# Graph message passing with summed edges, residual update and layer norm

A Trainium2 kernel in raw Bass, and a series of changes to it. Each change is traced through the code, then its result is given.

`TensorE` first forms the per-node product `Y`, to which `VectorE` adds the message bias. Edges are then handled in chunks of eight 128-edge tiles: `TensorE` transposes and multiplies edge features into `p_messages`, `VectorE` adds the gathered, row-copied or one-hot-picked node rows (the bias in the first five chunks, whose node rows `TensorE` multiplies), and `ScalarE` applies the rectifier. `TensorE` multiplies the messages by a one-hot of destinations into a 72-column window, which `VectorE` adds into `XZ` at a run-time start, or into all windows in turn when some chunk's destinations spread too far. A last phase multiplies `XZ` by the update weights, adds the residual and normalises each row. Each engine runs its own program, and explicit semaphore counts order them over three slots of most chunk buffers.

## The inputs

The reference program's inputs, by name, type and shape:

~~~text
x: float32 [6250, 64]
src: int32 [200000]
dst: int32 [200000]
edge_attr_64: float32 [200000, 64]
L0_gnn_M_W: float32 [64, 128]
L0_gnn_M_b: float32 [64]
L0_gnn_U_W: float32 [64, 128]
L0_gnn_U_b: float32 [64]
~~~

## The kernel

This version passes the check below. Parts that the changes do not touch are left out, as marked.

~~~python
import numpy as np
import concourse.bass as bass
from concourse import mybir
from contextlib import ExitStack
def gnn_residual_layernorm_kernel(
    nc: bass.Bass,
    x: bass.AP,
    src: bass.AP,
    dst: bass.AP,
    edge_attr: bass.AP,
    M_W: bass.AP,
    M_b: bass.AP,
    U_W: bass.AP,
    U_b: bass.AP,
    out: bass.AP,
):
    fp32 = mybir.dt.float32
    bf16 = mybir.dt.bfloat16
    i32 = mybir.dt.int32
    i16 = mybir.dt.int16
    ALU = mybir.AluOpType
    ACT = mybir.ActivationFunctionType
    AX = mybir.AxisListType
    P = 128
    N, D = x.shape
    NE = src.shape[0]
    TILES = 8
    PAIRS = TILES // 2
    CHUNK = TILES * P
    NC = NE // CHUNK
    TAIL = NE - NC * CHUNK
    TW = TAIL // P
    TP = TAIL - TW * P
    TT = TW + 1
    TQ = -(-TT // 2)
    W = 128
    NW = -(-N // W)
    NFULL = N // W
    NLAST = N - NFULL * W
    WIN = 72
    NWIN = -(-N // WIN)
    assert N <= 32767 and P == 128
    X = 5
    RT = 6
    RUN = RT * P
    G = 6
    SLOTS = 3
    FB = 8
    XB = 4
    X_FIRST = NFULL // 2 // FB * FB
    LAG = 2
    EPS = 1e-5
    NB = NC - P
    NB0 = NB // 16 * 16
    assert 0 < TP and TT <= TILES and 0 < NB < P
    def picked_tiles(c):
        if not X <= c < NC:
            return []
        return [TILES - 2, TILES - 1] if c % 3 == 0 or c % 72 == 4 else [TILES - 1]
    ROWS_TILE = TILES - 2
    ROWS_EVERY = 9
    ROWS_AT_ONCE = 16
    row_chunks = [c for c in range(2 * ROWS_EVERY + 1, NC, ROWS_EVERY) if ROWS_TILE not in picked_tiles(c)]
    row_steps = {row_chunks[t] - s: (t, P - s * ROWS_AT_ONCE - ROWS_AT_ONCE)
                 for t in range(len(row_chunks)) for s in range(-(-P // ROWS_AT_ONCE))}
    assert ROWS_EVERY * ROWS_AT_ONCE >= P and len(row_chunks) == len(range(2 * ROWS_EVERY + 1, NC, ROWS_EVERY))
    def gathered_tiles(c):
        if c == NC:
            return list(range(TT))
        return [j for j in range(TILES)
                if j not in picked_tiles(c) and not (c in row_chunks and j == ROWS_TILE)]
    picks = [(c, j) for c in range(NC + 1) for j in picked_tiles(c)]
    picks_of = {c: [k for k, (d, j) in enumerate(picks) if d == c] for c in range(NC + 3)}
    def gathered_by(c):
        return 16 * sum(len(gathered_tiles(d)) for d in range(c % G, c + 1, G))
    def loaded_by(c):
        return sum(16 if d < X else 32 for d in range(c % SLOTS, c + 1, SLOTS))
    edge_whole = edge_attr[0:X * CHUNK, :].rearrange("(c p j) d -> c p (j d)", p=P, j=TILES)
    edge_rows = edge_attr[0:NC * CHUNK, :].rearrange("(c e) d -> c e d", e=CHUNK)
    edge_runs = edge_rows[:, 0:RUN, :].rearrange("c (p j) d -> c p (j d)", p=P)
    edge_ones = edge_rows[:, RUN:CHUNK, :].rearrange("c (t e) d -> c e t d", e=P)
    def first_chunks(edge_values):
        return edge_values[0:X * CHUNK].rearrange("(c p j) -> p c j", p=P, j=TILES)
    def chunk_rows(edge_values):
        return edge_values[0:NC * CHUNK].rearrange("(c n) -> c n", n=CHUNK)
    T0, T1 = NC * CHUNK, NC * CHUNK + TW * P
    def tail_parts(edge_values):
        return (edge_values[T0:T1].rearrange("(p j) -> p j", p=P),
                edge_values[T1:NE].rearrange("(p j) -> p j", p=TP))
    edge_tail = (edge_attr[T0:T1, :].rearrange("(p j) d -> p (j d)", p=P), edge_attr[T1:NE, :])
# ... lines 91 to 95 left out
    with ctx:
        def sb(name, shape, dt=fp32):
            return ctx.enter_context(nc.sbuf_tensor(name, shape, dt))
        def pb(name):
            return ctx.enter_context(nc.psum_tensor(name, [P, 512], fp32))
        Y_rows = nc.dram_tensor("Y_rows", [N, D], fp32, kind="Internal").ap()
        Y_blocks = Y_rows[0:NFULL * W, :].rearrange("(b p) d -> p b d", p=W)
        def sem(name):
            return ctx.enter_context(nc.semaphore(name))
        src_first = sb("src_first", [P, X, TILES], i32)
        dst_first = sb("dst_first", [P, X, TILES], i32)
        src_all = sb("src_all", [P, NC, TILES], i32)
        dst_all = sb("dst_all", [P, NC, TILES])
        src_last = sb("src_last", [P, TT], i32)
        dst_last = sb("dst_last", [P, TT], i32)
        gathered = [sb(f"gathered{u}", [P, TILES * D]) for u in range(G)]
        row_sources = sb("row_sources", [len(row_chunks), P], i32)
        row_tile = [sb(f"row_tile{u}", [P, D]) for u in range(2)]
        edges = [sb(f"edges{u}", [P, TILES * D]) for u in range(SLOTS)]
        edges_T = [sb(f"edges_T{u}", [P, PAIRS * P]) for u in range(SLOTS)]
        x_rows_T = sb("x_rows_T", [P, PAIRS * P])
        messages = [sb(f"messages{u}", [P, TILES * D]) for u in range(SLOTS)]
        onehot = [sb(f"onehot{u}", [P, TILES, WIN]) for u in range(SLOTS)]
        onehot_src = [sb(f"onehot_src{u}", [P, NW, P], bf16) for u in range(SLOTS)]
        src_spread = [sb(f"src_spread{u}", [P, 2 * P], i32) for u in range(SLOTS)]
        match = [sb(f"match{u}", [P, 2 * P], i16) for u in range(2)]
        XZ = sb("XZ", [P, NW * W + W])
        x_pairs_T = sb("x_pairs_T", [P, -(-NW // 2) * W])
        xb = sb("xb", [P, NW, D])
        Y = sb("Y", [P, NW, D])
# ... lines 126 to 131 left out
        ident = sb("ident", [P, P])
        count = sb("count", [P, WIN], i32)
        window_start = sb("window_start", [P, NWIN])
        window_start_i = sb("window_start_i", [P, NWIN], i32)
        block_start_i = sb("block_start_i", [P, NW], i32)
        ones = sb("ones", [1, P])
# ... lines 138 to 144 left out
        src_rows = [onehot_src[1][:, 8 * h:8 * h + 16, :].rearrange("p b e -> p (b e)").bitcast(i32)
                    for h in (0, 2)]
        dst_rows = [XZ[:, h * CHUNK:(h + 1) * CHUNK].bitcast(i32) for h in range(2)]
        src_float = [onehot_src[0][:, 16 * h:16 * h + 16, :].rearrange("p b e -> p (b e)").bitcast(fp32)
                     for h in range(2)]
# ... lines 150 to 157 left out
        base_i = sb("base_i", [1, 2 * P], i32)
        base = sb("base", [P, 2 * P])
        widest = sb("widest", [1, 1])
        spread = sb("spread", [1, 1], i32)
        update_T = [onehot[k][0:D, :, :].rearrange("p t w -> p (t w)")[:, 0:XB * W] for k in range(SLOTS)]
        total = sb("total", [P, NW])
        mean = sb("mean", [P, NW])
        var = sb("var", [P, NW])
        std = sb("std", [P, NW])
        eps_col = sb("eps_col", [P, 1])
        p_edges_T = pb("p_edges_T")
        p_messages = [pb(f"p_messages{u}") for u in range(SLOTS)]
        p_dve = pb("p_dve")
        p_bc = pb("p_bc")
        p_pick = [pb(f"p_pick{u}") for u in range(2)]
        p_Y = [p_edges_T, p_bc]
        p_weights = p_bc
        p_spread = p_pick[0]
        p_index = p_pick
        p_x_rows_T = p_pick[1]
        p_update_T = p_messages
        p_update = p_Y
        p_count = p_dve[:, 0:WIN]
        p_match = [p_dve[:, P + u * P:P + (u + 1) * P].bitcast(i32) for u in range(2)]
        p_windows = [p_messages[u][D:P, 0:WIN] for u in range(SLOTS)]
        s_ident = sem("s_ident")
        s_iota = sem("s_iota")
        s_cleared = sem("s_cleared")
        s_eps = sem("s_eps")
        s_w_loaded = sem("s_w_loaded")
        s_bias_loaded = sem("s_bias_loaded")
        s_x_loaded = sem("s_x_loaded")
        s_x_more_loaded = sem("s_x_more_loaded")
        s_x_rest_loaded = sem("s_x_rest_loaded")
        s_src_first_loaded = sem("s_src_first_loaded")
        s_dst_first_loaded = sem("s_dst_first_loaded")
        s_src_rows_loaded = [sem(f"s_src_rows_loaded{h}") for h in range(2)]
        s_dst_rows_loaded = [sem(f"s_dst_rows_loaded{h}") for h in range(2)]
        s_dst_tail_loaded = sem("s_dst_tail_loaded")
        s_src_float = sem("s_src_float")
        s_dst_float = sem("s_dst_float")
        s_index_T = sem("s_index_T")
        s_index_even = sem("s_index_even")
        s_index_odd = sem("s_index_odd")
        s_last_cleared = sem("s_last_cleared")
        s_src_last_loaded = sem("s_src_last_loaded")
        s_dst_last_loaded = sem("s_dst_last_loaded")
        s_w_T = sem("s_w_T")
        s_w_ready = sem("s_w_ready")
        s_x_T = sem("s_x_T")
        s_x_copied = sem("s_x_copied")
        s_XZ = sem("s_XZ")
        s_least = sem("s_least")
        s_least_T = sem("s_least_T")
        s_base_row = sem("s_base_row")
        s_base_spread = sem("s_base_spread")
        s_base = sem("s_base")
        s_base_copied = sem("s_base_copied")
        s_dve = sem("s_dve")
        s_edges_loaded = [sem(f"s_edges_loaded{u}") for u in range(SLOTS)]
        s_gathered = [sem(f"s_gathered{u}") for u in range(G)]
        s_row_sources_loaded = sem("s_row_sources_loaded")
        s_rows_landed = [sem(f"s_rows_landed{u}") for u in range(2)]
        s_rows_copied = sem("s_rows_copied")
        s_edges_T = sem("s_edges_T")
        s_edges_T_copied = sem("s_edges_T_copied")
        s_x_rows_T = sem("s_x_rows_T")
        s_x_rows_T_copied = sem("s_x_rows_T_copied")
        s_rows_added = sem("s_rows_added")
        s_summed = sem("s_summed")
        s_messages = sem("s_messages")
        s_onehot = sem("s_onehot")
        s_chunk_added = sem("s_chunk_added")
        s_window = sem("s_window")
        s_window_added = sem("s_window_added")
        s_src_spread = [sem(f"s_src_spread{u}") for u in range(SLOTS)]
        s_match = sem("s_match")
        s_match_copied = sem("s_match_copied")
        s_onehot_src = sem("s_onehot_src")
        s_picked = sem("s_picked")
        s_pick_summed = sem("s_pick_summed")
        s_block_start = sem("s_block_start")
        s_Y_high = sem("s_Y_high")
        s_Y_rest = sem("s_Y_rest")
        s_Y_middle = sem("s_Y_middle")
        s_Y_low = sem("s_Y_low")
        s_Y_summed = sem("s_Y_summed")
        s_Y = sem("s_Y")
        s_Y_stored = sem("s_Y_stored")
        s_update_T = sem("s_update_T")
        s_update_relu = sem("s_update_relu")
        s_update = sem("s_update")
        s_h = sem("s_h")
        s_mean = sem("s_mean")
        s_centered = sem("s_centered")
        s_squared = sem("s_squared")
        s_var = sem("s_var")
        s_std = sem("s_std")
        s_scale = sem("s_scale")
        s_normed = sem("s_normed")
# ... lines 258 to 261 left out
        y_halves = [slice(0, X_FIRST), slice(X_FIRST, NW)]
        index_batches = [(h, t) for h in range(2) for t in (0, TILES // 2)]
        block = ctx.enter_context(nc.Block())
        @block.sync
        def _(sp):
# ... lines 267 to 278 left out
            def load_edges(c):
# ... lines 280 to 284 left out
                elif c < NC:
                    sp.dma_start(edges[u][:, 0:RT * D], edge_runs[c]).then_inc(s_edges_loaded[u], 16)
                    sp.dma_start(edges[u][:, RT * D:TILES * D].rearrange("p (t d) -> p t d", d=D),
                                 edge_ones[c]).then_inc(s_edges_loaded[u], 16)
                else:
                    sp.dma_start(edges[u][:, 0:TW * D], edge_tail[0]).then_inc(s_edges_loaded[u], 16)
                    sp.dma_start(edges[u][0:TP, TW * D:TT * D], edge_tail[1]).then_inc(s_edges_loaded[u], 16)
# ... lines 292 to 294 left out
            for tail, last, loaded in ((tail_parts(src), src_last, s_src_last_loaded),
                                       (tail_parts(dst), dst_last, s_dst_last_loaded)):
                sp.dma_start(last[:, 0:TW], tail[0]).then_inc(loaded, 16)
                sp.dma_start(last[0:TP, TW:TT], tail[1]).then_inc(loaded, 16)
            for g, (b0, b1) in enumerate(groups):
                sp.wait_ge(s_Y, g + 1)
# ... lines 301 to 308 left out
            def load_rows(t, r0):
                r1, r0 = r0 + ROWS_AT_ONCE, max(r0, 0)
                if t >= 2 and r0 == 0:
                    sp.wait_ge(s_rows_copied, t - 1)
                _, ends = nc.values_load_multi_w_load_instructions(
                    row_sources[t:t + 1, r0:r1], engines=(mybir.EngineType.SP,), min_val=0, max_val=N - 1,
                    skip_runtime_bounds_check_because="the ends of edges are nodes")
                for r, end in zip(range(r0, r1), ends):
                    sp.dma_start(row_tile[t % 2][r:r + 1, :], Y_rows[bass.ds(end, 1), :]).then_inc(s_rows_landed[t % 2], 16)
            for c in range(SLOTS, NC + 1):
                load_edges(c)
# ... lines 320 to 342 left out
            def gather(c, j, index, table, parts=P):
                nc.gpsimd.indirect_dma_start(
                    out=gathered[c % G][0:parts, j * D:(j + 1) * D], out_offset=None, in_=table,
                    in_offset=bass.IndirectOffsetOnAxis(ap=index, axis=0),
                ).then_inc(s_gathered[c % G], 16)
# ... lines 348 to 365 left out
            def apply_to_rows(g, values, op, done):
                b0, b1 = groups[g]
                nc.gpsimd.tensor_tensor(h[:, b0:b1, :], h[:, b0:b1, :],
                                        values[:, b0:b1].unsqueeze(2).to_broadcast([P, b1 - b0, D]),
                                        op).then_inc(done, 1)
# ... lines 371 to 378 left out
        def _(act):
            def load_rows(rows, values, loaded):
                for h0, (b0, n) in enumerate(halves):
                    full = n // 16 * 16
                    act.dma_start(rows[h0][0:full, :], chunk_rows(values)[b0:b0 + full, :]).then_inc(loaded[h0], 16)
                    if full < n:
                        act.dma_start(rows[h0][full:n, :],
                                      chunk_rows(values)[b0 + full:b0 + n, :]).then_inc(loaded[h0], 16)
            load_rows(src_rows, src, s_src_rows_loaded)
            load_rows(dst_rows, dst, s_dst_rows_loaded)
            act.dma_start(dst_tail[:, :], dst_tail_row).then_inc(s_dst_tail_loaded, 16)
            act.dma_start(dst_first[:, :, :], first_chunks(dst)).then_inc(s_dst_first_loaded, 16)
            def spread_src(c):
                q, j = c - X, picked_tiles(c)[0]
                if q >= SLOTS:
                    act.wait_ge(s_match, q - SLOTS + 1)
                act.dma_start(src_spread[q % SLOTS][:, 0:(TILES - j) * P],
                              src_chunks[c][:, j * P:CHUNK].to_broadcast([P, (TILES - j) * P])
                              ).then_inc(s_src_spread[q % SLOTS], 16)
# ... lines 398 to 400 left out
            nc.scalar.activation(std[:, 0:1], eps_col[:, 0:1], ACT.Sqrt)
            def rows_to_float(h0, rows, floats, loaded, done):
                n = halves[h0][1]
                act.wait_ge(loaded[h0], 16 * (1 + (n % 16 > 0)))
                nc.scalar.copy(floats[h0][0:n, :], rows[h0][0:n, :]).then_inc(done, 1)
            def copy_even_index(batch, target):
                h0, t = index_batches[batch % len(index_batches)]
                b0, n = halves[h0]
                act.wait_ge(s_index_T, batch + 1)
                nc.scalar.copy(target[:, b0:b0 + n, t:t + PAIRS].rearrange("p c j -> p j c"),
                               p_index[0][:, 0:PAIRS * n].rearrange("p (j c) -> p j c", j=PAIRS)
                               ).then_inc(s_index_even, 1)
# ... lines 413 to 420 left out
            def copy_block_start(b0, b1):
                nc.scalar.copy(block_start[:, b0:b1, :], block_start_i[:, b0:b1].unsqueeze(2)
                               .to_broadcast([P, b1 - b0, P])).then_inc(s_block_start, 1)
            def copy_high(g):
                b0, b1 = groups[g]
                act.wait_ge(s_Y, g + 1)
                nc.scalar.copy(Y_parts[:, b0:b1, 0:D], Y[:, b0:b1, :]).then_inc(s_Y_high, 1)
            def copy_middle(half):
                act.wait_ge(s_Y_rest, (X_FIRST // FB, len(groups))[half])
                nc.scalar.copy(Y_parts[:, y_halves[half], D:2 * D], sq[:, y_halves[half], :]).then_inc(s_Y_middle, 1)
            for g, (b0, b1) in enumerate(groups):
                act.wait_ge(s_x_T, g + 1)
                pairs, rows = -(-(b1 - b0) // 2), min(b1 - b0, 2) * D
                nc.scalar.copy(x_pairs_T[0:rows, b0 // 2 * W:(b0 // 2 + pairs) * W],
                               p_messages[g % SLOTS][0:rows, 0:pairs * W]).then_inc(s_x_copied, 1)
                if g >= 2:
                    copy_high(g - 2)
            for g in range(len(groups) - 2, len(groups)):
                copy_high(g)
            def copy_edges_T(c):
                pairs = PAIRS if c < NC else TQ
                act.wait_ge(s_edges_T, c + 1)
                nc.scalar.copy(edges_T[c % SLOTS][:, 0:pairs * P], p_edges_T[:, 0:pairs * P]
                               ).then_inc(s_edges_T_copied, 1)
            def copy_x_rows_T(c):
                act.wait_ge(s_x_rows_T, c + 1)
                nc.scalar.copy(x_rows_T[:, :], p_x_rows_T[:, 0:PAIRS * P]).then_inc(s_x_rows_T_copied, 1)
            def match_src(c):
                q, n = c - X, len(picks_of[c]) * P
                act.wait_ge(s_src_spread[q % SLOTS], 16 * (q // SLOTS + 1))
                if q >= 2:
                    act.wait_ge(s_match_copied, q - 1)
                nc.scalar.activation(match[q % 2][:, 0:n], src_spread[q % SLOTS][:, 0:n], ACT.Identity,
                                     bias=minus_node[:, 0:1]).then_inc(s_match, 1)
            def rectify(c):
                pairs = PAIRS if c < NC else TQ
                act.wait_ge(s_rows_added, c + 1)
                nc.scalar.activation(messages[c % SLOTS][:, 0:pairs * P], p_messages[c % SLOTS][:, 0:pairs * P],
                                     ACT.Relu).then_inc(s_messages, 1)
            def copy_rows(c):
                t = row_chunks.index(c)
                act.wait_ge(s_rows_landed[t % 2], 16 * P * (t // 2 + 1))
                nc.scalar.copy(gathered[c % G][:, ROWS_TILE * D:(ROWS_TILE + 1) * D], row_tile[t % 2][:, :]
                               ).then_inc(s_rows_copied, 1)
# ... lines 465 to 490 left out
            def relu_update(k):
                b0, b1 = x_groups[k]
                if k >= SLOTS:
                    act.wait_ge(s_update, k - SLOTS + 1)
                act.wait_ge(s_update_T, k + 1)
                nc.scalar.activation(update_T[k % SLOTS][:, 0:(b1 - b0) * W],
                                     p_update_T[k % SLOTS][0:D, 0:(b1 - b0) * W],
                                     ACT.Relu, bias=u_bias[:, 0:1]).then_inc(s_update_relu, 1)
            def square(g):
                b0, b1 = groups[g]
                act.wait_ge(s_centered, g + 1)
                nc.scalar.activation(sq[:, b0:b1, :], h[:, b0:b1, :], ACT.Square).then_inc(s_squared, 1)
            def root(g):
                b0, b1 = groups[g]
                act.wait_ge(s_var, g + 1)
                nc.scalar.activation(std[:, b0:b1], var[:, b0:b1], ACT.Sqrt, bias=eps_col[:, 0:1],
                                     scale=1.0 / D).then_inc(s_std, 1)
# ... lines 508 to 515 left out
        def _(dve):
            chain = [0]
            def link(ins):
                chain[0] += 1
                ins.then_inc(s_dve, 1)
                dve.wait_ge(s_dve, chain[0])
# ... lines 522 to 537 left out
            def copy_odd_index(batch, target):
                h0, t = index_batches[batch % len(index_batches)]
                b0, n = halves[h0]
                dve.wait_ge(s_index_T, batch + 1)
                nc.vector.tensor_copy(target[:, b0:b0 + n, t:t + PAIRS].rearrange("p c j -> p j c"),
                                      p_index[1][:, 0:PAIRS * n].rearrange("p (j c) -> p j c", j=PAIRS)
                                      ).then_inc(s_index_odd, 1)
            def check_dst(k, n, rows):
                nc.vector.tensor_reduce(least[0:n, k:k + 1], rows, AX.X, ALU.min)
                link(nc.vector.tensor_reduce(most[0:n, k:k + 1], rows, AX.X, ALU.max))
                return nc.vector.tensor_tensor(span[0:n, k:k + 1], most[0:n, k:k + 1], least[0:n, k:k + 1],
                                               ALU.subtract)
            copy_odd_index(1, src_all)
            copy_odd_index(3, src_all)
            for h0, (b0, n) in enumerate(halves):
                dve.wait_ge(s_dst_rows_loaded[h0], 16 * (1 + (n % 16 > 0)))
                check_dst(h0, n, dst_rows[h0][0:n, :])
            dve.wait_ge(s_dst_tail_loaded, 16)
# ... lines 556 to 564 left out
            link(nc.vector.tensor_tensor(widest[:, :], widest[:, :], span[0:1, 2:3], ALU.max))
            nc.vector.tensor_scalar(spread[:, :], widest[:, :], float(WIN), None, ALU.is_ge).then_inc(s_base, 1)
            dve.wait_ge(s_base_spread, 1)
            nc.vector.tensor_copy(base[:, 0:NC + 1], p_bc[:, 0:NC + 1]).then_inc(s_base_copied, 1)
# ... lines 569 to 572 left out
            def first_rest(g):
                b0, b1 = groups[g]
                dve.wait_ge(s_Y_high, g + 1)
                nc.vector.tensor_tensor(sq[:, b0:b1, :], Y[:, b0:b1, :], Y_parts[:, b0:b1, 0:D],
                                        ALU.subtract).then_inc(s_Y_rest, 1)
            def second_rest(half):
                dve.wait_ge(s_Y_middle, half + 1)
                nc.vector.tensor_tensor(Y_parts[:, y_halves[half], 2 * D:3 * D], sq[:, y_halves[half], :],
                                        Y_parts[:, y_halves[half], D:2 * D], ALU.subtract).then_inc(s_Y_low, 1)
            dve.wait_ge(s_bias_loaded, 2 * 16)
            for g, (b0, b1) in enumerate(groups):
                dve.wait_ge(s_Y_summed, g + 1)
                nc.vector.tensor_tensor(Y[:, b0:b1, :],
                                        p_Y[g % 2][:, 0:(b1 - b0) * D].rearrange("p (b d) -> p b d", d=D),
                                        m_bias[:, :, :].to_broadcast([P, b1 - b0, D]), ALU.add).then_inc(s_Y, 1)
                if g >= 2:
                    first_rest(g - 2)
            for g in range(len(groups) - 2, len(groups)):
                first_rest(g)
            nc.vector.memset(XZ[D:P, :], 0.0)
            dve.wait_ge(s_base_copied, 1)
            dve.wait_ge(s_base, 1)
            count_b = p_count.unsqueeze(1).to_broadcast([P, TILES, WIN])
            def ends_of(c):
                return (dst_all[:, c, :], TILES) if c < NC else (dst_last[:, :], TT)
            def compare(c, start):
                nodes, tiles = ends_of(c)
                nc.vector.scalar_tensor_tensor(
                    out=onehot[c % SLOTS][:, 0:tiles, :], in0=count_b[:, 0:tiles, :], scalar=start,
                    in1=nodes.unsqueeze(2).to_broadcast([P, tiles, WIN]),
                    op0=ALU.add, op1=ALU.is_equal).then_inc(s_onehot, 1)
            def sum_pick(k):
                c, j = picks[k]
                dve.wait_ge(s_picked, k + 1)
                nc.vector.tensor_reduce(
                    gathered[c % G][:, j * D:(j + 1) * D],
                    p_pick[k % 2][:, 0:3 * D].rearrange("p (t d) -> p d t", d=D), AX.X, ALU.add
                ).then_inc(s_pick_summed, 1)
            def add_rows(c):
                dve.wait_ge(s_summed, c + 1)
                if c < X:
                    sums = p_messages[c % SLOTS][:, :].rearrange("p (t d) -> p t d", d=D)
                    nc.vector.tensor_tensor(sums, sums, m_bias[:, :, :].to_broadcast([P, TILES, D]),
                                            ALU.add).then_inc(s_rows_added, 1)
                else:
                    cols = (TILES if c < NC else TT) * D
                    dve.wait_ge(s_gathered[c % G], gathered_by(c))
                    if c in row_chunks:
                        dve.wait_ge(s_rows_copied, row_chunks.index(c) + 1)
                    if picks_of[c]:
                        dve.wait_ge(s_pick_summed, picks_of[c][-1] + 1)
                    sums = p_messages[c % SLOTS][:, 0:cols]
                    nc.vector.tensor_tensor(sums, sums, gathered[c % G][:, 0:cols], ALU.add).then_inc(s_rows_added, 1)
            def copy_match(c):
                q, n = c - X, len(picks_of[c]) * D
                dve.wait_ge(s_match, q + 1)
                nc.vector.tensor_scalar(p_match[q % 2][:, 0:n], match[q % 2][:, 0:2 * n].bitcast(i32), 0, None,
                                        ALU.bitwise_or).then_inc(s_match_copied, 1)
                dve.wait_ge(s_match_copied, q + 1)
            def compare_src(c, k):
                q, t = c - X, k - picks_of[c][0]
                if k >= SLOTS:
                    dve.wait_ge(s_picked, k - SLOTS + 1)
                sources = p_match[q % 2][:, t * D:(t + 1) * D].bitcast(i16)
                nc.vector.tensor_tensor(onehot_src[k % SLOTS][:, :, :],
                                        sources.unsqueeze(1).to_broadcast([P, NW, P]),
                                        block_start[:, :, :], ALU.is_equal).then_inc(s_onehot_src, 1)
            def add_window(c):
                start = dve.value_load(base_i[0:1, c:c + 1], min_val=0, max_val=N - 1)
                dve.wait_ge(s_window, c + 1)
                columns = XZ[D:P, bass.ds(start, WIN)]
                nc.vector.tensor_tensor(columns, columns, p_windows[c % SLOTS], ALU.add).then_inc(s_chunk_added, 1)
            def add_all_windows(c):
                with dve.Fori(0, NWIN) as w:
                    compare(c, window_start[:, bass.ds(w, 1)])
                    dve.wait_ge(s_window, c * NWIN + w + 1)
                    columns = XZ[D:P, bass.ds(w * WIN, WIN)]
                    nc.vector.tensor_tensor(columns, columns, p_windows[c % SLOTS],
                                            ALU.add).then_inc(s_window_added, 1)
                dve.wait_ge(s_window_added, (c + 1) * NWIN)
                dve.sem_inc(s_chunk_added, 1)
            def chunks(narrow):
                dve.wait_ge(s_dst_last_loaded, 2 * 16)
                for c in range(NC + 1):
                    for k in picks_of[c]:
                        sum_pick(k)
                    if narrow:
                        compare(c, base[:, c:c + 1])
                        if c > 0:
                            add_window(c - 1)
                    elif c > 0:
                        add_all_windows(c - 1)
                    add_rows(c)
                    if c < 2:
                        second_rest(c)
                    if c == X - 2:
                        dve.wait_ge(s_block_start, 2)
                    if picks_of[c + 2]:
                        copy_match(c + 2)
                    for k in picks_of[c + 2]:
                        compare_src(c + 2, k)
                if narrow:
                    add_window(NC)
                else:
                    add_all_windows(NC)
            is_spread = dve.value_load(spread[0:1, 0:1], min_val=0, max_val=1)
            with dve.If(is_spread == 0):
                chunks(True)
            with dve.Else():
                chunks(False)
            def add_x(g):
                b0, b1 = groups[g]
                hg = h[:, b0:b1, :]
                dve.wait_ge(s_update, min((g + 1) * FB // XB, len(x_groups)))
                nc.vector.tensor_tensor(hg, p_update[g % 2][:, 0:(b1 - b0) * D].rearrange("p (b d) -> p b d", d=D),
                                        xb[:, b0:b1, :], ALU.add).then_inc(s_h, 1)
                dve.wait_ge(s_h, g + 1)
                link(nc.vector.reduce_sum(total[:, b0:b1], hg, AX.X))
                nc.vector.tensor_scalar(mean[:, b0:b1], total[:, b0:b1], -1.0 / D, None,
                                        ALU.mult).then_inc(s_mean, 1)
            def sum_squares(g):
                b0, b1 = groups[g]
                dve.wait_ge(s_squared, g + 1)
                nc.vector.reduce_sum(var[:, b0:b1], sq[:, b0:b1, :], AX.X).then_inc(s_var, 1)
            def invert(g):
                b0, b1 = groups[g]
                dve.wait_ge(s_std, g + 1)
                nc.vector.reciprocal(std[:, b0:b1], std[:, b0:b1]).then_inc(s_scale, 1)
            for g in range(len(groups) + LAG + 1):
# ... lines 702 to 705 left out
                if g > LAG:
                    invert(g - LAG - 1)
        @block.tensor
        def _(pe):
            def turn_index(batch, floats, ready):
                h0, t = index_batches[batch % len(index_batches)]
                n = halves[h0][1]
                pe.wait_ge(ready, h0 + 1)
                if batch >= 2:
                    pe.wait_ge((s_index_even, s_index_odd)[batch % 2], batch // 2)
                for j in range(t, t + PAIRS):
                    ends = floats[h0][0:n, j:RUN:RT] if j < RT else floats[h0][0:n, j * P:(j + 1) * P]
                    last = nc.tensor.transpose(p_index[batch % 2][:, (j - t) * n:(j - t + 1) * n], ends,
                                               ident[0:n, 0:n])
                last.then_inc(s_index_T, 1)
            def spread_base():
                pe.wait_ge(s_least, 1)
                for k, n in ((0, P), (1, NB)):
                    nc.tensor.transpose(p_spread[0:1, k * P:k * P + n], least[0:n, k:k + 1], ident[0:n, 0:n])
                    last = nc.tensor.transpose(p_spread[0:1, (2 + k) * P:(2 + k) * P + n], span[0:n, k:k + 1],
                                               ident[0:n, 0:n])
                last.then_inc(s_least_T, 1)
                pe.wait_ge(s_base_row, 1)
                nc.tensor.matmul(p_bc[:, 0:NC + 1], ones[0:1, :], base_row[0:1, 0:NC + 1],
                                 start=True, stop=True).then_inc(s_base_spread, 1)
            def transpose_x(g):
# ... lines 732 to 738 left out
                for b in range(b0, b1, 2):
                    n = min(2, b1 - b)
                    last = nc.tensor.transpose(p_messages[g % SLOTS][0:n * D, (b - b0) // 2 * W:((b - b0) // 2 + 1) * W],
                                               xb[:, b:b + n, :].rearrange("p n d -> p (n d)"), ident[:, :])
                last.then_inc(s_x_T, 1)
            def sum_Y(g):
                b0, b1 = groups[g]
                pe.wait_ge(s_x_copied, g + 1)
                if g >= 2:
                    pe.wait_ge(s_Y, g - 1)
                for b in range(b0, b1, 2):
                    width = min(2, b1 - b) * D
                    last = nc.tensor.matmul(p_Y[g % 2][:, (b - b0) * D:(b - b0) * D + width],
                                            x_pairs_T[0:width, b // 2 * W:(b // 2 + 1) * W],
                                            w_gathered[0:width, 0:width], start=True, stop=True)
                last.then_inc(s_Y_summed, 1)
            pe.wait_ge(s_ident, 2)
            pe.wait_ge(s_w_loaded, 2 * 16)
            for k, w in enumerate((m_stage[:, 0, :, :].rearrange("o t d -> o (t d)"),
                                   m_stage[:, 1, :, :].rearrange("o t d -> o (t d)"), u_stage[:, :])):
                last = nc.tensor.transpose(p_weights[:, k * D:(k + 1) * D], w, ident[0:D, 0:D])
            last.then_inc(s_w_T, 1)
            for batch in range(4):
                turn_index(batch, src_float, s_src_float)
# ... lines 763 to 775 left out
            def transpose_edges(c):
                u = c % SLOTS
                pe.wait_ge(s_edges_loaded[u], loaded_by(c))
                for q in range(PAIRS if c < NC else TQ):
                    last = nc.tensor.transpose(p_edges_T[:, q * P:(q + 1) * P], edges[u][:, q * P:(q + 1) * P],
                                               ident[:, :])
                last.then_inc(s_edges_T, 1)
            def transpose_x_rows(c):
                pe.wait_ge(s_gathered[c % G], gathered_by(c))
                for q in range(PAIRS):
                    last = nc.tensor.transpose(p_x_rows_T[:, q * P:(q + 1) * P], gathered[c % G][:, q * P:(q + 1) * P],
                                               ident[:, :])
                last.then_inc(s_x_rows_T, 1)
            def add_edges(c):
                u, pairs = c % SLOTS, PAIRS if c < NC else TQ
                if c >= SLOTS:
                    pe.wait_ge(s_chunk_added, c - SLOTS + 1)
                pe.wait_ge(s_edges_T_copied, c + 1)
                for q in range(pairs):
                    last = nc.tensor.matmul(p_messages[u][:, q * P:(q + 1) * P], edges_T[u][:, q * P:(q + 1) * P],
                                            w_edges[:, :], start=(q == 0), stop=(c >= X and q == pairs - 1))
                if c < X:
                    pe.wait_ge(s_x_rows_T_copied, c + 1)
                    for q in range(PAIRS):
                        last = nc.tensor.matmul(p_messages[u][:, q * P:(q + 1) * P], x_rows_T[:, q * P:(q + 1) * P],
                                                w_gathered[:, :], start=False, stop=(q == PAIRS - 1))
                last.then_inc(s_summed, 1)
            def pick(k):
                if k == 0:
                    pe.wait_ge(s_Y_low, 2)
                if k >= 2:
                    pe.wait_ge(s_pick_summed, k - 1)
                pe.wait_ge(s_onehot_src, k + 1)
                for b in range(NW):
                    last = nc.tensor.matmul(p_pick[k % 2][:, 0:3 * D], onehot_src[k % SLOTS][:, b, :],
                                            Y_parts[:, b, :], start=(b == 0), stop=(b == NW - 1))
                last.then_inc(s_picked, 1)
            def sum_window(c):
                u, tiles = c % SLOTS, TILES if c < NC else TT
                for j in range(tiles):
                    last = nc.tensor.matmul(p_windows[u], messages[u][:, j * D:(j + 1) * D],
                                            onehot[u][:, j, :], start=(j == 0), stop=(j == tiles - 1))
                last.then_inc(s_window, 1)
            def one_window(c):
                pe.wait_ge(s_messages, c + 1)
                pe.wait_ge(s_onehot, c + 1)
                sum_window(c)
            def all_windows(c):
                pe.wait_ge(s_messages, c + 1)
                with pe.Fori(0, NWIN) as w:
                    pe.wait_ge(s_onehot, c * NWIN + w + 1)
                    sum_window(c)
            def chunks(windows):
                transpose_edges(0)
                transpose_x_rows(0)
                for c in range(NC + 1):
                    add_edges(c)
                    if c > 0:
                        windows(c - 1)
                    if c < NC:
                        transpose_edges(c + 1)
                    if c + 1 < X:
                        transpose_x_rows(c + 1)
                    for k in picks_of[c + 1]:
                        pick(k)
                windows(NC)
# ... lines 842 to 845 left out
            with pe.Else():
                chunks(all_windows)
            pe.wait_ge(s_chunk_added, NC + 1)
            pe.wait_ge(s_XZ, 1)
            def sum_update(k):
                b0, b1 = x_groups[k]
                if k >= SLOTS:
                    pe.wait_ge(s_update_relu, k - SLOTS + 1)
                nc.tensor.matmul(p_update_T[k % SLOTS][0:D, 0:(b1 - b0) * W], w_update[:, :],
                                 XZ[:, b0 * W:b1 * W], start=True, stop=True).then_inc(s_update_T, 1)
            def turn_update(k):
                g = k * XB // FB
                first = groups[g][0]
                if g >= 2:
                    pe.wait_ge(s_h, g - 1)
                pe.wait_ge(s_update_relu, k + 1)
                b0, b1 = x_groups[k]
                for b in range(b0, b1):
                    last = nc.tensor.transpose(p_update[g % 2][:, (b - first) * D:(b - first + 1) * D],
                                               update_T[k % SLOTS][:, (b - b0) * W:(b - b0 + 1) * W],
                                               ident[0:D, 0:D])
                last.then_inc(s_update, 1)
            for k in range(len(x_groups) + 1):
                if k < len(x_groups):
# ... lines 870 to 872 left out
_INS = ['x', 'src', 'dst', 'edge_attr_64', 'L0_gnn_M_W', 'L0_gnn_M_b', 'L0_gnn_U_W', 'L0_gnn_U_b']
_OUTS = [((6250, 64), 'float32')]
def kernel(**inputs):
# ... lines 876 to 881 left out
    for name in _INS:
        a = _np.ascontiguousarray(inputs[name])
        arrays[f"in_{name}_dram"] = a
        args.append(nc.dram_tensor(f"in_{name}_dram", a.shape, _mybir.dt.from_np(a.dtype), kind="ExternalInput").ap())
    for i, (shape, dtype) in enumerate(_OUTS):
        dt = _mybir.dt.from_np(_np.dtype(dtype))
        args.append(nc.dram_tensor(f"out_{i}_dram", shape, dt, kind="ExternalOutput").ap())
# ... lines 889 to 892 left out
~~~

## The check

Each version is built for the chip and then run in the instruction-level simulator with its race detector on. The run must end, and the outputs must be finite and agree with the reference within bounds. A version can fail by a data race (a PSUM bank conflict among them), a semaphore race, a deadlock, NaN or inf, wrong values, a read of memory that it has not written, or a refusal by the build. The simulator fills memory that was never written with NaN and refuses most reads of bytes that still belong to an earlier tile.

## Change 1, to the kernel above

~~~diff
--- before.py
+++ after.py
@@ -56,7 +56,7 @@
     def picked_tiles(c):
         if not X <= c < NC:
             return []
-        return [TILES - 2, TILES - 1] if c % 3 == 0 or c % 72 == 4 else [TILES - 1]
+        return [TILES - 2, TILES - 1] if c % 9 in (0, 3, 6) or c % 18 == 8 else [TILES - 1]
     ROWS_TILE = TILES - 2
     ROWS_EVERY = 9
     ROWS_AT_ONCE = 16
~~~

The condition in `picked_tiles` that gives a chunk a second picked tile now adds chunks with `c % 18 == 8` in place of those with `c % 72 == 4`. Two things are to be checked: whether no chunk in `row_chunks` has `ROWS_TILE` among its picked tiles, and whether the waits on `s_picked` and `s_pick_summed` can all be met when neighbouring chunks each have two picks.

`c % 9 in (0, 3, 6)` selects the same chunks as `c % 3 == 0`, and `c % 18 == 8` selects only chunks with remainder 8 modulo 9. `row_chunks` starts at 19 and steps by 9, so each candidate has remainder 1. The sets never meet, no candidate is filtered out, and the assertion on the two lengths holds. `gathered_by` counts from the same lists.

Chunks 5 to 10 now own picks 0; 1, 2; 3; 4, 5; 6, 7; 8. In `VectorE` iteration 7, `compare_src(9, 7)` waits for `s_picked` 5, posted by `pick(4)` in `TensorE` iteration 7. `pick(4)` needs `s_pick_summed` 3 and `s_onehot_src` 5, both from `VectorE` iteration 6. Ahead of it, `add_edges(7)` needs `s_chunk_added` 5, and `windows(6)` needs one-hots that `VectorE` issues before that `compare_src` in either branch.

`pick(5)` needs sum 3, which opens `VectorE` iteration 7; `pick(6)` and `pick(7)` need sums 4 and 5, which open iteration 8. With at most two picks per chunk, every wait names earlier work.

Verdict: it passes the check.

Result: the version passed the check.

## Change 2, to the kernel above

~~~diff
--- before.py
+++ after.py
@@ -179,7 +179,7 @@
         p_update = p_Y
         p_count = p_dve[:, 0:WIN]
         p_match = [p_dve[:, P + u * P:P + (u + 1) * P].bitcast(i32) for u in range(2)]
-        p_windows = [p_messages[u][D:P, 0:WIN] for u in range(SLOTS)]
+        p_windows = [[p_messages[u][h0 * D:(h0 + 1) * D, 0:WIN] for h0 in range(2)] for u in range(SLOTS)]
         s_ident = sem("s_ident")
         s_iota = sem("s_iota")
         s_cleared = sem("s_cleared")
@@ -230,6 +230,7 @@
         s_chunk_added = sem("s_chunk_added")
         s_window = sem("s_window")
         s_window_added = sem("s_window_added")
+        s_even_added = sem("s_even_added")
         s_src_spread = [sem(f"s_src_spread{u}") for u in range(SLOTS)]
         s_match = sem("s_match")
         s_match_copied = sem("s_match_copied")
@@ -637,18 +638,31 @@
                 nc.vector.tensor_tensor(onehot_src[k % SLOTS][:, :, :],
                                         sources.unsqueeze(1).to_broadcast([P, NW, P]),
                                         block_start[:, :, :], ALU.is_equal).then_inc(s_onehot_src, 1)
-            def add_window(c):
+            def add_even(c, columns):
+                nc.vector.tensor_tensor(columns, columns, p_windows[c % SLOTS][0], ALU.add).then_inc(s_even_added, 1)
+            def add_odd(c, columns):
+                return nc.vector.tensor_tensor(columns, columns, p_windows[c % SLOTS][1], ALU.add)
+            def window_columns(c):
                 start = dve.value_load(base_i[0:1, c:c + 1], min_val=0, max_val=N - 1)
+                return XZ[D:P, bass.ds(start, WIN)]
+            def start_window(c):
+                columns = window_columns(c)
+                if c > 0:
+                    dve.wait_ge(s_chunk_added, c)
                 dve.wait_ge(s_window, c + 1)
-                columns = XZ[D:P, bass.ds(start, WIN)]
-                nc.vector.tensor_tensor(columns, columns, p_windows[c % SLOTS], ALU.add).then_inc(s_chunk_added, 1)
+                add_even(c, columns)
+                return columns
+            def end_window(c, columns):
+                dve.wait_ge(s_even_added, c + 1)
+                add_odd(c, columns).then_inc(s_chunk_added, 1)
             def add_all_windows(c):
                 with dve.Fori(0, NWIN) as w:
                     compare(c, window_start[:, bass.ds(w, 1)])
                     dve.wait_ge(s_window, c * NWIN + w + 1)
                     columns = XZ[D:P, bass.ds(w * WIN, WIN)]
-                    nc.vector.tensor_tensor(columns, columns, p_windows[c % SLOTS],
-                                            ALU.add).then_inc(s_window_added, 1)
+                    add_even(c, columns)
+                    dve.wait_ge(s_even_added, c * NWIN + w + 1)
+                    add_odd(c, columns).then_inc(s_window_added, 1)
                 dve.wait_ge(s_window_added, (c + 1) * NWIN)
                 dve.sem_inc(s_chunk_added, 1)
             def chunks(narrow):
@@ -659,10 +673,12 @@
                     if narrow:
                         compare(c, base[:, c:c + 1])
                         if c > 0:
-                            add_window(c - 1)
+                            columns = start_window(c - 1)
                     elif c > 0:
                         add_all_windows(c - 1)
                     add_rows(c)
+                    if narrow and c > 0:
+                        end_window(c - 1, columns)
                     if c < 2:
                         second_rest(c)
                     if c == X - 2:
@@ -672,7 +688,7 @@
                     for k in picks_of[c + 2]:
                         compare_src(c + 2, k)
                 if narrow:
-                    add_window(NC)
+                    end_window(NC, start_window(NC))
                 else:
                     add_all_windows(NC)
             is_spread = dve.value_load(spread[0:1, 0:1], min_val=0, max_val=1)
@@ -813,8 +829,8 @@
             def sum_window(c):
                 u, tiles = c % SLOTS, TILES if c < NC else TT
                 for j in range(tiles):
-                    last = nc.tensor.matmul(p_windows[u], messages[u][:, j * D:(j + 1) * D],
-                                            onehot[u][:, j, :], start=(j == 0), stop=(j == tiles - 1))
+                    last = nc.tensor.matmul(p_windows[u][j % 2], messages[u][:, j * D:(j + 1) * D],
+                                            onehot[u][:, j, :], start=(j < 2), stop=(j >= tiles - 2))
                 last.then_inc(s_window, 1)
             def one_window(c):
                 pe.wait_ge(s_messages, c + 1)
~~~

Window sums are split into even and odd tiles on two halves of `p_windows`, added to `XZ` by `start_window` and `end_window`, with a wait on `s_chunk_added` in `start_window`. Two things are to be checked: whether each add into `XZ` is ordered after the previous add on overlapping columns, and whether `p_messages` is reused only after both halves of `p_windows` have been read.

In the narrow branch `add_even` posts `s_even_added`, `end_window(c, columns)` waits for count c + 1, and its `add_odd` posts `s_chunk_added`. `start_window(c)` waits for `s_chunk_added` c, so chunk 1's even add starts only after chunk 0's odd add has posted count 1. Each of these waits names an add that `VectorE` issued earlier, so the adds form one chain whatever the run-time starts are. In the wide branch `c * NWIN + w + 1` orders each pair, different `w` use disjoint columns, and `s_window_added` closes the chunk.

`add_edges(c)` refills bank c % 3 after `s_chunk_added` c - 2. For c = 3 that is count 1, posted by chunk 0's odd add, which had itself waited for the even add: both halves have been read. The wide branch reaches its `sem_inc` only after all `NWIN` odd adds.

That narrow post comes in `VectorE` iteration 1, behind `add_rows(1)`, which waits only for `add_edges(1)`. For a later c the post lies in iteration c - 2, and what its `add_rows(c - 2)` needs of `TensorE`, `add_edges(c - 2)` and that chunk's picks, is issued before `add_edges(c)`, so no circle closes. `add_rows(c)`, between the two adds of chunk c - 1, writes a different bank.

Verdict: it passes the check.

Result: the version passed the check.

## Change 3, on top of change 2

~~~diff
--- before.py
+++ after.py
@@ -56,7 +56,7 @@
     def picked_tiles(c):
         if not X <= c < NC:
             return []
-        return [TILES - 2, TILES - 1] if c % 3 == 0 or c % 72 == 4 else [TILES - 1]
+        return [TILES - 2, TILES - 1] if c % 9 in (0, 3, 6) or c % 18 == 8 else [TILES - 1]
     ROWS_TILE = TILES - 2
     ROWS_EVERY = 9
     ROWS_AT_ONCE = 16
~~~

The condition in `picked_tiles` replaces the two-pick chunks at `c % 72 == 4` with those at `c % 18 == 8`, in the version with split window sums. Two things are to be checked: whether `compare_src` and `pick` reuse `onehot_src` and `p_pick` only after their last readers, and whether the `s_chunk_added` wait in `start_window` orders the adds into `XZ` without blocking the picks.

`compare_src` for pick k writes `onehot_src[k % SLOTS]` after `s_picked` k - 2, which `pick(k - 3)`, the slot's last reader, posts. `pick(k)` writes `p_pick[k % 2]` after `s_pick_summed` k - 1, posted by `sum_pick(k - 2)`, the bank's last reader. Both rules go by pick number, so they hold for any distribution over chunks. Chunks 5 to 10 own picks 0; 1, 2; 3; 4, 5; 6, 7; 8, with 8 and 9 the neighbouring double chunks.

In `VectorE` iteration 7, `start_window(6)` waits for `s_chunk_added` 6, posted by `end_window(5)` in iteration 6. That odd add waits only for the even add of its own chunk and is issued earlier by the same engine, so the wait is always met and chains the adds into `XZ`.

`compare_src(9, 7)` then waits for `pick(4)` in `TensorE` iteration 7. Before that pick, `add_edges(7)` needs `s_chunk_added` 5, from `end_window(4)` in `VectorE` iteration 5, and `windows(6)` needs one-hots and row sums that `VectorE` issues before that `compare_src`. `pick(4)` needs sum 2 and one-hot 4, both issued in iteration 6. `pick(6)` and `pick(7)` need sums 4 and 5, which open iteration 8 ahead of `start_window(7)`.

Verdict: it passes the check.

Result: the version passed the check.
